# A change to a kernel

A Trainium2 kernel in raw Bass. Each change is traced through the code before it is run; then its result is given, and at the end why.

## The inputs

From the reference program:

~~~python
kernel_name = 'mk_gnn_resnorm_d1_gnn_r32_35d9a3'
~~~

The reference program's inputs, by name, type and shape:

~~~text
x: float32 [3125, 128]
src: int32 [53125]
dst: int32 [53125]
edge_attr_64: float32 [53125, 64]
L0_gnn_W1: float32 [320, 128]
L0_gnn_b1: float32 [128]
L0_gnn_W2: float32 [128, 128]
L0_gnn_b2: float32 [128]
L0_gnn_Wg: float32 [256, 128]
L0_gnn_bg: float32 [128]
L0_gnn_Wt: float32 [256, 128]
L0_gnn_bt: float32 [128]
L0_gnn_gamma: float32 [128]
L0_gnn_beta: float32 [128]
~~~

## The kernel

This version passes the check below. Parts that the changes do not touch are left out, as marked.

~~~python
from contextlib import ExitStack
import numpy as np
import concourse.bass as bass
from concourse import mybir
ALU = mybir.AluOpType
ACT = mybir.ActivationFunctionType
AX = mybir.AxisListType
F32 = mybir.dt.float32
I32 = mybir.dt.int32
F32R = mybir.dt.float32r
BF16 = mybir.dt.bfloat16
F16 = mybir.dt.float16
U16 = mybir.dt.uint16
P = 128
D = 128
# ... lines 16 to 22 left out
CLOSE = 3
# ... lines 24 to 42 left out
def gnn_kernel(nc, x, xT, src_pt, dst_pt, dst_flat, base_tab, open_tab, efT,
# ... lines 44 to 46 left out
    NB, NT, ITERS = shapes(N, dst_pt.shape[1] * P)
    FINAL = ITERS - 1
# ... lines 49 to 52 left out
    LAST = NB - 1
    LAST_S = 1
    NS = 2
# ... lines 56 to 59 left out
    with ExitStack() as ctx:
        def sb(name, shape, dt=F32):
            return ctx.enter_context(nc.sbuf_tensor(name, shape, dt))
        def ps(name, shape):
            return ctx.enter_context(nc.psum_tensor(name, shape, F32))
        def sem(name):
            return ctx.enter_context(nc.semaphore(name))
# ... lines 67 to 70 left out
        x_all = sb("x_all", [P, NB, D])
# ... lines 72 to 84 left out
        beta_bc = sb("beta_bc", [P, D])
# ... lines 86 to 137 left out
        xb = [sb(f"xb{s}", [P, D]) for s in range(NS)]
# ... lines 139 to 141 left out
        mvs = sb("mvs", [P, 2, 2])
# ... lines 143 to 146 left out
        rstd = sb("rstd", [P, 2])
        mv_one = sb("mv_one", [P, 2])
# ... lines 149 to 152 left out
        mv_out = sb("mv_out", [P, 2])
        rstd_out = sb("rstd_out", [P, 1])
        rstd_pair = sb("rstd_pair", [P, 2])
        mv_end = sb("mv_end", [P, 2])
        rstd_end = sb("rstd_end", [P, 1])
# ... lines 158 to 163 left out
        sgath = sb("sgath", [P, 2, D])
        sh = sb("sh", [P, D])
        shift = sb("shift", [P, 1])
        soh = sb("soh", [P, P])
        pre = [ps(f"pre{j}", [P, GT * D]) for j in range(NG)]
        pagg = [ps(f"pagg{r}", [P, 512]) for r in range(SUMS)]
        pnx = ps("pnx", [P, 512])
        pna = ps("pna", [P, 512])
        pflag = pagg[1]
        pfold = pnx
        pxw = pagg[1]
        psrcb = pna[:, KEPT:KEPT + NQ * P // 2]
        px = [pnx, pre[0]]
        pa = [pna, pre[1]]
        turned = [pnx, pna]
        banks = pre + pagg[0:1]
        XCH = 4
        NCH = -(-NB // XCH)
        STORES = ((0, 3), (3, 5), (5, NCH))
        w1s_in = sem("w1s_in")
        w1d_in = sem("w1d_in")
        xT_in = [sem(f"xT_in{c}") for c in range(NCH)]
        tab_in = sem("tab_in")
        wgt_in = sem("wgt_in")
        b1_in = sem("b1_in")
        bc_in = sem("bc_in")
        src_in = sem("src_in")
        win_in = sem("win_in")
        ones_ready = sem("ones_ready")
        iota_ready = sem("iota_ready")
        tab_mm = sem("tab_mm")
        psrc_sb = sem("psrc_sb")
        pdst_sb = sem("pdst_sb")
        psrc_out = sem("psrc_out")
        pdst_out = sem("pdst_out")
        prep = sem("prep")
        PREP = 21
        BASE_COL = 7
        NODE_P = 4
        ids_ready = sem("ids_ready")
# ... lines 204 to 209 stand in the diff
        bad_mm = sem("bad_mm")
        flag_ready = sem("flag_ready")
        vec_zero = sem("vec_zero")
        half = sem("half")
        fold_mm = sem("fold_mm")
        fold_ready = sem("fold_ready")
        edges_in = [sem(f"edges_in{j}") for j in range(NG)]
        window_in = [sem(f"window_in{j}") for j in range(NG)]
        gath_in = [sem(f"gath_in{j}") for j in range(NG)]
        idx_ready = sem("idx_ready")
        srcf_ready = sem("srcf_ready")
        src16_ready = sem("src16_ready")
        src16_out = sem("src16_out")
        srcb_in = sem("srcb_in")
        srcb_kept = sem("srcb_kept")
        part_ready = [sem(f"part_ready{k}") for k in range(PIECES)]
        rest_ready = sem("rest_ready")
        pick_ready = [sem(f"pick_ready{q}") for q in range(NQ)]
        turn_done = sem("turn_done")
        rowsT_ready = sem("rowsT_ready")
        away_ready = sem("away_ready")
        ohT_ready = sem("ohT_ready")
        cnt_kept = sem("cnt_kept")
        vec_split = sem("vec_split")
        bias_in = sem("bias_in")
        cnt_ready = sem("cnt_ready")
        oh_ready = sem("oh_ready")
        pre_done = [sem(f"pre_done{j}") for j in range(NG)]
        sum_done = sem("sum_done")
        h_ready = sem("h_ready")
        zero_ready = sem("zero_ready")
        agg_done = sem("agg_done")
        sums_kept = sem("sums_kept")
        pair_ready = sem("pair_ready")
        shift_done = sem("shift_done")
        added = sem("added")
        root_ready = sem("root_ready")
        power_ready = sem("power_ready")
        passed = sem("passed")
        blk_in = [sem(f"blk_in{s}") for s in range(NS)]
# ... lines 250 to 256 left out
        chain = [sem(f"chain{s}") for s in range(NS)]
# ... lines 258 to 273 left out
        def first(b):
            return isinstance(b, int) and b == 0
        def in_turn(b):
            return (b, 0, b)
        ENDING = (LAST, LAST_S, 0)
        NEWTON = 3
        AT_MOM1 = 4
        AT_RSTD = AT_MOM1 + 2
        AT_APPLY = AT_RSTD + 2 + 3 * NEWTON
        AT_MOM2 = AT_APPLY + 2
        CHAIN = AT_MOM2 + 2
        CHAIN_ONE = CHAIN + 2 + 2 * NEWTON
        ROOT = 1 + 3 * NEWTON
        CLOSING_2 = (LAST - 2) * CHAIN
        CLOSING_1 = CLOSING_2 + CHAIN - ROOT
        def take_waits(eng):
            eng.sem_inc(passed, 1)
        def near(i, j, d):
            up, jj = divmod(j + d, NG)
            ii = i + up if up else i
            if isinstance(ii, int) and not 0 <= ii < ITERS:
                return None
            return ii, jj
        def out_buffer(b):
            return oblk_end[b - (LAST + 1 - OWN)] if isinstance(b, int) and b > LAST - OWN else oblk
        def closed(i, back=0):
            b = i - (LAG + back)
            return None if isinstance(b, int) and b < 0 else b
        def run_iterations(eng, body, between={}):
# ... lines 303 to 306 left out
            with eng.Fori(LAG + 3, FINAL - 1) as i:
                body(i)
            body(FINAL - 1)
            body(FINAL)
        def is_picked(i, j):
            return j in PICKED and (not isinstance(i, int) or OPENING <= i < FINAL)
        def gathers(i, j):
            return PC if is_picked(i, j) else GT
        def gathered(i, j):
            if j not in PICKED:
                return i * (16 * GT) + 16 * GT
            if isinstance(i, int):
# ... lines 319 to 322 left out
        def load_edges(eng, i, j):
            e0 = (i * TILES + j * GT) * P
            eng.dma_start(dstb[DE:P, j, :],
                          dst_flat[0:1, bass.ds(e0, GT * P)].to_broadcast([WIN, GT * P])).then_inc(edges_in[j], 16)
            eng.dma_start(edge_rows(i)[0:DE, j, :], efT[:, bass.ds(e0, GT * P)]).then_inc(edges_in[j], 16)
        def load_base(eng, i, j):
            return eng.value_load(base_i[0:1, bass.ds(i * NG + j, 1)], min_val=0, max_val=N)
        def out_store(eng, b):
            eng.wait_ge(out_ready, b + 1)
            if isinstance(b, int) and b == LAST:
                eng.dma_start(out[b * P:N, :], out_buffer(b)[0:ROWS_LAST, :]).then_inc(out_done, 16)
            else:
                eng.dma_start(out[bass.ds(b * P, P), :], out_buffer(b)[:, :]).then_inc(out_done, 16)
# ... lines 336 to 341 left out
        def _(sp):
# ... lines 343 to 349 left out
            for j in range(NG):
                base = load_base(sp, 0, j)
                sp.dma_start(xw[:, j, :], xT[:, bass.ds(base, WIN)]).then_inc(xw_in, 16)
# ... lines 353 to 363 left out
            def load_rest():
# ... lines 365 to 367 left out
                sp.dma_start(beta_bc[:, :], beta.to_broadcast([P, D])).then_inc(bc_in, 16)
            def load_sources(i):
                if isinstance(i, int) and i == OPENING:
# ... lines 371 to 374 left out
                sp.dma_start(srcb[:, :], src16_d[bass.ds(i, 1), :].to_broadcast([P, NQ * P])).then_inc(srcb_in, 16)
            def block_load(b, s=0):
# ... lines 377 to 379 left out
                sp.dma_start(xT_blk[s][:, :], xT[:, bass.ds(b * P, P)]).then_inc(sent, 16)
                sp.dma_start(x_all[:, bass.ds(b, 1), :].rearrange("p a f -> p (a f)"),
                             x[bass.ds(b * P, P), :]).then_inc(sent, 16)
            def body(i):
                if first(i):
                    return
                for j in range(NG):
# ... lines 387 to 390 left out
                    if not (isinstance(i, int) and i == 1 and j < AHEAD):
                        load_edges(sp, i, j)
                    if isinstance(i, int) and i == 1 and j == 0:
                        sp.wait_ge(pdst_out, 16 * len(STORES))
                    sp.dma_start(win[DE:P, j, :], pdst_d[bass.ds(base, WIN), :]).then_inc(window_in[j], 16)
                    if j == 1 and closed(i, 1) is not None:
# ... lines 397 to 404 left out
            with sp.If(bad_v == 0):
# ... lines 406 to 409 left out
                block_load(LAST - 1)
                block_load(LAST, LAST_S)
                for b in range(LAST - 3, LAST - 1):
                    out_store(sp, b)
                out_store(sp, LAST - 1)
                out_store(sp, LAST)
            with sp.Else():
                load_rest()
                def load_tile(t):
                    if not isinstance(t, int):
                        sp.wait_ge(g_pre, t)
                    sp.dma_start(sef[:, :], efT[:, bass.ds(t * P, P)]).then_inc(g_ef, 16)
                load_tile(0)
                with sp.Fori(1, NT) as t:
                    load_tile(t)
                loop_blocks(sp, block_load)
            sp.wait_ge(out_done, 16 * NB)
        @block.gpsimd
        def _(pool):
            nc.gpsimd.iota(iota_i[:, :], pattern=[[1, P]], base=0, channel_multiplier=0).then_inc(iota_ready, 1)
            nc.gpsimd.iota(node_i[:, :], pattern=[[0, 1]], base=WIN, channel_multiplier=-1).then_inc(iota_ready, 1)
            pool.wait_ge(src_in, 16)
            for j in range(NG):
                for c in range(GT):
                    nc.gpsimd.indirect_dma_start(
                        out=gath[:, j, c, :], out_offset=None, in_=x,
                        in_offset=bass.IndirectOffsetOnAxis(ap=src_i[:, j * GT + c:j * GT + c + 1], axis=0)
                    ).then_inc(gath_in[j], 16)
            pool.wait_ge(flag_ready, 1)
            bad_v = pool.value_load(flag[0:1, 0:1], min_val=0, max_val=3 * P)
            def body(i):
                if first(i):
                    return
                for j in range(NG):
                    if isinstance(i, int) and i == 1:
                        pool.wait_ge(idx_ready, 1)
                        pool.wait_ge(turn_done, j + 1)
                    else:
                        pool.wait_ge(idx_ready, i * NG + (j + 2 - 2 * NG))
                        pool.wait_ge(sum_done, i * NG + (j + 1 - 2 * NG))
                        take_waits(pool)
                    for c in range(gathers(i, j)):
                        nc.gpsimd.indirect_dma_start(
                            out=gath[:, j, c, :], out_offset=None, in_=psrc_d,
                            in_offset=bass.IndirectOffsetOnAxis(ap=idx[:, j, c:c + 1], axis=0)).then_inc(gath_in[j], 16)
            pool.wait_ge(psrc_out, 16 * len(STORES))
            def root(k, y):
                n = 2 if k < 2 else 1
                nc.gpsimd.tensor_tensor(y, var_eps[k][:, 0:n], power[:, 0:n], ALU.pow).then_inc(root_ready, 1)
            with pool.If(bad_v == 0):
                run_iterations(pool, body)
                pool.wait_ge(power_ready, 1)
                pool.wait_ge(chain[0], CLOSING_2 + AT_RSTD + 1)
                root(0, rstd[:, :])
                pool.wait_ge(chain[0], CLOSING_1 + AT_RSTD + 1)
                root(1, rstd_pair[:, :])
                pool.wait_ge(chain[1], AT_RSTD + 1)
                root(3, rstd_end[:, :])
                pool.wait_ge(chain[0], CLOSING_1 + CHAIN - ROOT + 1)
                root(2, rstd_out[:, :])
                pool.wait_ge(chain[1], CHAIN - ROOT + 1)
                root(4, rstd_one[:, :])
            with pool.Else():
                pool.wait_ge(pdst_out, 16 * len(STORES))
                def gather_tile(t):
                    pool.wait_ge(g_idx, t + 1)
                    if not isinstance(t, int):
                        pool.wait_ge(g_sum, t)
                        take_waits(pool)
                    for c, table in enumerate((psrc_d, pdst_d)):
                        nc.gpsimd.indirect_dma_start(
                            out=sgath[:, c, :], out_offset=None, in_=table,
                            in_offset=bass.IndirectOffsetOnAxis(ap=sidx[:, c:c + 1], axis=0)).then_inc(g_gath, 16)
                gather_tile(0)
                with pool.Fori(1, NT) as t:
                    gather_tile(t)
        @block.scalar
        def _(act):
            act.dma_start(src_i[:, :], src_pt).then_inc(src_in, 16)
            act.dma_start(base_i[:, :], base_tab.to_broadcast([P, NBASE])).then_inc(base_in, 16)
            act.dma_start(dst_i[:, :], dst_pt).then_inc(tab_in, 16)
            act.dma_start(open_i[:, :], open_tab.to_broadcast([P, NBASE])).then_inc(tab_in, 16)
            act.wait_ge(ones_ready, 1)
            nc.scalar.activation(sh[:, 0:1], ones[:, 0:1], ACT.Silu).then_inc(half, 1)
            act.wait_ge(src_in, 16)
            nc.scalar.activation(idx[:, :, :], src_i[:, TILES:2 * TILES].rearrange("p (j c) -> p j c", c=GT),
                                 ACT.Copy).then_inc(idx_ready, 1)
            nc.scalar.activation(aggcnt[:, 0, :].rearrange("p (b f) -> p b f", f=P),
                                 ones[:, :].rearrange("p (a f) -> p a f", a=1).to_broadcast([P, NB, P]),
                                 ACT.Copy, scale=0.0).then_inc(zero_ready, 1)
            act.wait_ge(prep, NODE_P)
            nc.scalar.activation(node_ids[:, :, :], iota_f[:, 0:NB].rearrange("p (b a) -> p b a", a=1)
                                 .to_broadcast([P, NB, P]), ACT.Identity, bias=node_p[:, 0:1],
                                 scale=float(P)).then_inc(ids_ready, 1)
            act.wait_ge(xT_in[EDGES_AT], 16)
            for j in range(NG):
                load_edges(act, 0, j)
            def load_weights():
                for dst_ap, src_ap in ((wx[:, 0:D], Wg[0:D, :]), (wx[:, D:2 * D], Wt[0:D, :]),
                                       (wa[:, 0:D], Wg[D:2 * D, :]), (wa[:, D:2 * D], Wt[D:2 * D, :]),
                                       (vec[0:1, 2 * D:3 * D], bg), (vec[0:1, 3 * D:4 * D], bt)):
                    act.dma_start(dst_ap, src_ap).then_inc(wgt_in, 16)
            def halve():
                act.wait_ge(wgt_in, 16 * 8)
                for w in (wx[:, 0:D], wa[:, 0:D], vec[0:1, 2 * D:3 * D]):
# ... lines 515 to 525 left out
            def stage_copy(b, s, m):
                if not first(m):
                    act.wait_ge(node_mm, b)
                nc.scalar.activation(ablk[s][:, :], aggcnt[:, 0, bass.ds(b * P, P)], ACT.Copy).then_inc(ablk_ready, 1)
# ... lines 530 to 539 left out
            def onehot_T(i, j):
                act.wait_ge(edges_in[j], i * 32 + 32)
                nc.scalar.activation(edge_rows(i)[DE:P, j, :], dstb[DE:P, j, :], ACT.Abs,
                                     bias=base_col[DE:P, bass.ds(i * NG + j, 1)]).then_inc(away_ready, 1)
# ... lines 544 to 546 left out
            def next_idx(i, j):
                act.wait_ge(gath_in[j], gathered(i, j))
                nc.scalar.activation(idx[:, j, :], src_i[:, bass.ds(i * TILES + (TILES + j * GT), GT)],
# ... lines 550 to 555 left out
            def keep_sources(i):
                act.wait_ge(srcb_in, i * 16 - 16 * (OPENING - 1))
                if isinstance(i, int) and i == OPENING:
# ... lines 559 to 585 left out
            def body(i):
                for j in range(NG):
                    if not (isinstance(i, int) and (i in (0, FINAL) or i == 1 and j == 0)):
# ... lines 589 to 591 left out
                    if isinstance(i, int) and i == FINAL and j == CLOSE:
                        act.wait_ge(added, i * NG + CLOSE)
                        stage_copy(*in_turn(closed(i)))
                        stage_xg(*in_turn(closed(i)))
                        silu(i, j)
                        keep_sums(i, j)
                        stage_tanh(*in_turn(LAST - 1))
# ... lines 599 to 607 left out
                    if j == 0 and not (isinstance(i, int) and i == 1):
                        onehot_T(*near(i, j, 3))
                    if j == 1 and closed(i, 1) is not None:
                        stage_tanh(*in_turn(closed(i, 1)))
# ... lines 612 to 614 left out
                    if j == 0 and isinstance(i, int) and i == 1:
                        onehot_T(1, 3)
                    if j == 1 and isinstance(i, int) and i == 1:
                        halve()
                    if j == 0 and closed(i, 1) is not None:
                        stage_xg(*in_turn(closed(i, 1)))
                    if j > 0 and near(i, j, 3):
                        onehot_T(*near(i, j, 3))
                    if j == CLOSE and closed(i) is not None:
                        act.wait_ge(added, i * NG + CLOSE)
                        stage_copy(*in_turn(closed(i)))
                    if j == 1 and closed(i, 3) is not None:
                        out_store(act, closed(i, 3))
                    if isinstance(i, int) and i == 2 and j == 1:
# ... lines 629 to 634 left out
            with act.If(bad_v == 0):
# ... lines 636 to 641 left out
                stage_copy(*ENDING)
                stage_xg(*ENDING)
                stage_tanh(*ENDING)
            with act.Else():
# ... lines 646 to 649 left out
                def idx_tile(t):
                    if not isinstance(t, int):
                        act.wait_ge(g_gath, 32 * t)
                    nc.scalar.activation(sidx[:, 0:1], src_i[:, bass.ds(t, 1)], ACT.Copy).then_inc(g_idx_half, 1)
                    nc.scalar.activation(sidx[:, 1:2], dst_i[:, bass.ds(t, 1)], ACT.Copy).then_inc(g_idx, 1)
                    act.wait_ge(g_sum, t + 1)
                    if not isinstance(t, int):
# ... lines 657 to 662 left out
                def stage(b):
                    stage_copy(*in_turn(b))
                    stage_xg(*in_turn(b))
                    stage_tanh(*in_turn(b))
# ... lines 667 to 669 left out
        def _(pe):
# ... lines 671 to 689 left out
            for w, w_in in ((w1s, w1s_in), (w1d, w1d_in)):
                pe.wait_ge(w_in, 16)
                for c in range(NCH):
                    lo, hi = c * XCH, min((c + 1) * XCH, NB)
                    if w is w1s:
# ... lines 695 to 707 left out
                if w is w1s:
# ... lines 709 to 730 left out
            def node_bias(b, s, m):
                if isinstance(b, int):
# ... lines 733 to 737 left out
            def node_agg(b, s, m):
                if isinstance(b, int):
# ... lines 740 to 755 left out
            def open_picks(i, j):
                if isinstance(i, int) and i == OPENING:
# ... lines 758 to 802 left out
            def body(i):
                for j in range(NG):
                    if near(i, j, -1):
                        agg_products(*near(i, j, -1))
                    if j == 0 and closed(i, 1) is not None:
                        node_x(*in_turn(closed(i, 1)))
                        node_bias(*in_turn(closed(i, 1)))
                    if near(i, j, 2) and not first(near(i, j, 2)[0]):
                        pre_products(*near(i, j, 2))
                    if isinstance(i, int) and i == FINAL and j == CLOSE:
                        node_x(*in_turn(LAST - 1))
                        node_x(*ENDING)
                    if near(i, j, -1):
                        shift_sums(*near(i, j, -1))
                    if j == 0 and closed(i, 1) is not None:
# ... lines 818 to 820 left out
                        node_agg(*in_turn(closed(i, 1)))
# ... lines 822 to 825 left out
                    if isinstance(i, int) and i == FINAL and j == CLOSE:
                        idle_products(2, 7)
                    if isinstance(i, int) and i == 1 and j == 2:
                        fold()
            with pe.If(bad_v == 0):
# ... lines 831 to 839 left out
                node_agg(*in_turn(LAST - 1))
                node_bias(*in_turn(LAST - 1))
                agg_products(FINAL, NG - 1)
                shift_sums(FINAL, NG - 1)
                node_agg(*ENDING)
                node_bias(*ENDING)
            with pe.Else():
                pe.wait_ge(pdst_sb, NCH)
                fold()
                def sum_tile(t):
                    pe.wait_ge(g_ef, t * 16 + 16)
                    if not isinstance(t, int):
# ... lines 852 to 864 left out
                def stage(b):
                    node_x(*in_turn(b))
                    node_bias(*in_turn(b))
                    node_agg(*in_turn(b))
                loop_blocks(pe, stage)
        @block.vector
        def _(dve):
# ... lines 872 to 874 left out
            nc.vector.memset(mvs[:, :, :], 1.0).then_inc(prep, 1)
# ... lines 876 to 881 left out
            nc.vector.tensor_scalar(node_p[:, :], node_f[:, :], -1.0, float(WIN + AWAY), ALU.mult, ALU.add).then_inc(prep, 1)
            nc.vector.tensor_scalar(ident[:, :], iota_f[:, :], node_f[:, 0:1], float(WIN), ALU.add,
# ... lines 884 to 891 left out
            nc.vector.tensor_scalar(base_col[:, :], base_f[:, :], -1.0, node_f[:, 0:1], ALU.mult,
                                    ALU.add).then_inc(prep, 1)
            def keep_chunk(n):
# ... lines 895 to 899 left out
                else:
                    b1v = b1_bc[:, :].rearrange("p (a f) -> p a f", a=1).to_broadcast([P, hi - lo, D])
                    nc.vector.tensor_tensor(pst[:, 1, lo:hi, :], bk, b1v, ALU.add).then_inc(pdst_sb, 1)
# ... lines 903 to 924 left out
            nc.vector.tensor_reduce(bad[:, 3:4], bad[:, 0:3], AX.X, ALU.add).then_inc(bad_ready, 1)
# ... lines 926 to 929 left out
            nc.vector.tensor_scalar(src16[:, :], pflag[0:ITERS, P:(1 + NQ) * P], float(AWAY), None,
                                    ALU.add).then_inc(src16_ready, 1)
# ... lines 932 to 937 left out
            nc.vector.tensor_tensor(win[DE:P, :, :], pxw[DE:P, 0:NG * D].rearrange("p (j f) -> p j f", f=D),
                                    b1_bc[DE:P, :].rearrange("p (a f) -> p a f", a=1).to_broadcast([WIN, NG, D]),
                                    ALU.add).then_inc(xw_ready, 1)
            done(5)
            nc.vector.tensor_copy(ident16[:, :], ident[:, :]).then_inc(prep, 1)
            nc.vector.tensor_tensor(pair[:, :], ident[:, 0:WIN], ident[:, WIN:P], ALU.add).then_inc(pair_ready, 1)
            nc.vector.memset(biasw[:, :], 0.0).then_inc(prep, 1)
            for s in range(NS):
                nc.vector.memset(cblk[s][:, :], 0.0).then_inc(prep, 1)
            done(19)
            for row in (HI, LO):
                nc.vector.memset(biasw[row:row + 1, 2 * D:2 * D + 1], 1.0).then_inc(vec_zero, 1)
            for s in range(NS):
                nc.vector.memset(cblk[s][EACH:EACH + PIECES, :], 1.0).then_inc(prep, 1)
            dve.wait_ge(flag_ready, 1)
            bad_v = dve.value_load(flag[0:1, 0:1], min_val=0, max_val=3 * P)
            MAGIC = float(0x5F3759DF - 0x40400000)
            def after(s, m, n, per):
                dve.wait_ge(chain[s], m * per + n)
            def count_rows(b, s, m):
                if not first(m):
                    dve.wait_ge(node_x_mm, b)
                blk = bass.ds(b * P, P)
                nc.vector.tensor_scalar(cblk[s][HI:LO + 1, :], aggcnt[HI:LO + 1, 1, blk], 1.0, None,
                                        ALU.max).then_inc(cnt_ready, 1)
                nc.vector.tensor_scalar(cblk[s][SOME:SOME + PIECES, :], aggcnt[SOME:SOME + PIECES, 1, blk], 0.0, None,
                                        ALU.is_gt).then_inc(cnt_ready, 1)
                dve.wait_ge(cnt_ready, b * 2 + 2)
                nc.vector.scalar_tensor_tensor(out=cblk[s][LO:LO + 1, :], in0=aggcnt[LO:LO + 1, 1, blk], scalar=1.0,
                                               in1=cblk[s][LO:LO + 1, :], op0=ALU.max,
                                               op1=ALU.subtract).then_inc(cblk_ready, 1)
            def split_bias():
                dve.wait_ge(fold_ready, 2)
                nc.vector.tensor_copy(vec_parts[:, 0, :], vec[:, :]).then_inc(vec_split, 1)
                dve.wait_ge(vec_split, 1)
                nc.vector.tensor_tensor(vec_rest[:, :], vec[:, :], vec_parts[:, 0, :],
                                        ALU.subtract).then_inc(vec_split, 1)
                dve.wait_ge(vec_split, 2)
                nc.vector.tensor_copy(vec_parts[:, 1, :], vec_rest[:, :]).then_inc(vec_split, 1)
                dve.wait_ge(vec_split, 3)
                nc.vector.tensor_tensor(vec_parts[:, 2, :], vec_rest[:, :], vec_parts[:, 1, :],
                                        ALU.subtract).then_inc(vec_split, 1)
            def gate_sum(b, s, m, per=CHAIN, less=0):
                dve.wait_ge(xg_ready, b + 1)
                nc.vector.reciprocal(rcp[s][:, :], px[s][:, 2 * D:2 * D + 1]).then_inc(chain[s], 1)
                after(s, m, 1 - less, per)
                dve.wait_ge(node_mm, b + 1)
                if not first(m):
# ... lines 986 to 997 stand in the diff
                xv = x_all[:, bass.ds(b, 1), :].rearrange("p a f -> p (a f)")
                nc.vector.tensor_tensor(diff[s][:, :], xv, th[s][:, D:2 * D], ALU.subtract).then_inc(chain[s], 1)
                if shift:
                    shift_x(b, s, m)
                after(s, m, (2 if shift else 3) - less, per)
                nc.vector.scalar_tensor_tensor(out=mix[s][:, :], in0=th[s][:, 0:D], scalar=1.0, in1=diff[s][:, :],
                                               op0=ALU.add, op1=ALU.mult).then_inc(chain[s], 1)
                after(s, m, AT_MOM1 - less, per)
                nc.vector.scalar_tensor_tensor(out=upd[s][:, :], in0=mix[s][:, :], scalar=0.5,
                                               in1=th[s][:, D:2 * D], op0=ALU.mult, op1=ALU.add).then_inc(upd_ready, 1)
                dve.wait_ge(upd_ready, b + 1)
                nc.vector.bn_stats(stats[s][:, :], upd[s][:, :]).then_inc(chain[s], 1)
                after(s, m, AT_MOM1 + 1 - less, per)
                if not isinstance(b, int):
                    take_waits(dve)
                nc.vector.bn_aggr(mv, stats[s][:, :]).then_inc(chain[s], 1)
            def rsqrt_pair(s, m, per=CHAIN):
                after(s, m, AT_RSTD, per)
                nc.vector.tensor_scalar(nhv[:, :], mvs[:, :, 1], EPS, -0.5, ALU.add, ALU.mult).then_inc(chain[s], 1)
                after(s, m, AT_RSTD + 1, per)
                nc.vector.tensor_scalar(yi[:, :], nhv[:, :].bitcast(I32), -0.5, MAGIC,
                                        ALU.mult, ALU.add).then_inc(chain[s], 1)
                for step in range(NEWTON):
                    y = rstd[:, :] if step else yi[:, :].bitcast(F32)
                    after(s, m, AT_RSTD + 2 + 3 * step, per)
                    nc.vector.tensor_tensor(ysq[:, :], y, y, ALU.mult).then_inc(chain[s], 1)
                    after(s, m, AT_RSTD + 3 + 3 * step, per)
                    nc.vector.tensor_tensor(yst[:, :], ysq[:, :], nhv[:, :], ALU.mult).then_inc(chain[s], 1)
                    after(s, m, AT_RSTD + 4 + 3 * step, per)
                    nc.vector.scalar_tensor_tensor(out=rstd[:, :], in0=yst[:, :], scalar=1.5, in1=y,
                                                   op0=ALU.add, op1=ALU.mult).then_inc(chain[s], 1)
            def add_eps(k, var, s, n):
                after(s, 0, n, CHAIN)
                nc.vector.tensor_scalar(var_eps[k][:, 0:(2 if k < 2 else 1)], var, EPS, None, ALU.add).then_inc(chain[s], 1)
            def scale_in(b, s, m, per=CHAIN, less=0, mean=mvs[:, 0, 0:1]):
# ... lines 1033 to 1042 stand in the diff
                after(s, m, AT_MOM2 + 1 - less, per)
                if not isinstance(b, int):
                    take_waits(dve)
                nc.vector.bn_aggr(mv, stats[s][:, :]).then_inc(chain[s], 1)
            def norm_out(b, s, mv, y):
                if out_buffer(b) is oblk and not first(b):
                    dve.wait_ge(out_done, b * 16)
                nc.vector.tensor_scalar(out_buffer(b)[:, :], ysum[s][:, :], mv, y, ALU.subtract,
                                        ALU.mult).then_inc(out_ready, 1)
            def norm_one(b, s, m, per):
                after(s, m, CHAIN, per)
                nc.vector.tensor_scalar(nhv_one[:, :], mv_one[:, 1:2], EPS, -0.5, ALU.add, ALU.mult).then_inc(chain[s], 1)
                after(s, m, CHAIN + 1, per)
                nc.vector.tensor_scalar(yi_one[:, :], nhv_one[:, :].bitcast(I32), -0.5, MAGIC,
                                        ALU.mult, ALU.add).then_inc(chain[s], 1)
                for step in range(NEWTON):
                    y = rstd_one[:, :] if step else yi_one[:, :].bitcast(F32)
                    after(s, m, CHAIN + 2 + 2 * step, per)
                    nc.vector.scalar_tensor_tensor(out=yst_one[:, :], in0=y, scalar=y, in1=nhv_one[:, :],
                                                   op0=ALU.mult, op1=ALU.mult).then_inc(chain[s], 1)
                    after(s, m, CHAIN + 3 + 2 * step, per)
                    nc.vector.scalar_tensor_tensor(out=rstd_one[:, :], in0=yst_one[:, :], scalar=1.5, in1=y,
                                                   op0=ALU.add, op1=ALU.mult).then_inc(chain[s], 1)
                after(s, m, CHAIN_ONE, per)
                norm_out(b, s, mv_one[:, 0:1], rstd_one[:, :])
            def prepare(i, j):
                if not first(i):
                    dve.wait_ge(agg_done, i * NG + (j + 1 - NG))
                i0 = iota_f[:, 0:WIN].rearrange("p (a w) -> p a w", a=1).to_broadcast([P, GT, WIN])
                r0 = (rel[:, bass.ds(i * TILES + j * GT, GT)].rearrange("p (k a) -> p k a", a=1)
                      .to_broadcast([P, GT, WIN]))
                nc.vector.tensor_tensor(onehot[:, j, :, :], i0, r0, ALU.is_equal).then_inc(oh_ready, 1)
            def add_rows(i, j):
                dve.wait_ge(pre_done[j], i + 1)
                dve.wait_ge(gath_in[j], gathered(i, j))
                z = pre[j][:, 0:gathers(i, j) * D].rearrange("p (c f) -> p c f", f=D)
                nc.vector.tensor_tensor(z, z, gath[:, j, 0:gathers(i, j), :], ALU.add).then_inc(sum_done, 1)
            def pick_sources(i, j, lo, hi):
                q = PICKED.index(j)
                dve.wait_ge(srcb_kept, i - (OPENING - 1))
                row = psrcb[:, q * P // 2:(q + 1) * P // 2].bitcast(U16)
                for b0 in range(lo, hi, SPAN):
                    pk = nc.vector.tensor_tensor(pick[q][:, b0:b0 + SPAN, :],
                                                 row.rearrange("p (a e) -> p a e", a=1)
                                                 .to_broadcast([P, SPAN, P]), node_ids[:, b0:b0 + SPAN, :],
                                                 ALU.is_equal)
                if hi == NB:
                    pk.then_inc(pick_ready[q], 1)
            def add_window(i, j, base):
                dve.wait_ge(shift_done, i * NG + (j + 1))
                if not (first(i) and j == 0):
                    dve.wait_ge(added, i * NG + j)
                w = aggcnt[:, :, bass.ds(base, WIN)]
                nc.vector.tensor_tensor(w, w, pagg[j % SUMS][:, D:D + 2 * WIN]
                                        .rearrange("p (a w) -> p a w", w=WIN), ALU.add).then_inc(added, 1)
            def norm_pair(b):
                rsqrt_pair(0, b)
                if not first(b):
                    after(0, b, AT_APPLY, CHAIN)
                    norm_out(b - 1, 0, mvs[:, 1, 0:1], rstd[:, 1:2])
                scale_in(b, 0, b)
                norm_in(b, 0, b)
            def body(i):
# ... lines 1106 to 1111 stand in the diff
                    if back:
                        base = load_base(dve, *back)
                    if near(i, j, 1) and j < CLOSE and not first(i):
                        prepare(*near(i, j, 1))
                    if isinstance(i, int) and i == 1 and j == 1:
                        third_piece(1).then_inc(part_ready[2], 1)
                    if j == 2 and closed(i, 1) is not None and not (isinstance(i, int) and i == FINAL):
                        norm_pair(closed(i, 1))
                    picks = near(i, j, NG) and is_picked(*near(i, j, NG))
                    if picks:
                        pick_sources(*near(i, j, NG), 0, 2 * SPAN)
                    if back:
                        add_window(*back, base)
                    if j == 0 and closed(i, 1) is not None:
                        gate_sum(*in_turn(closed(i, 1)))
                    if j == CLOSE and closed(i) is not None:
                        dve.wait_ge(added, i * NG + CLOSE)
                        count_rows(*in_turn(closed(i)))
                    if picks:
                        pick_sources(*near(i, j, NG), 2 * SPAN, NB)
                    if near(i, j, 1) and j == CLOSE:
                        prepare(*near(i, j, 1))
                    if j == 3 and closed(i, 1) is not None:
                        moments_out(*in_turn(closed(i, 1)), mvs[:, 1, :])
                    if j == 1 and closed(i, 1) is not None and not (isinstance(i, int) and i == FINAL):
                        mix_in(*in_turn(closed(i, 1)))
            def third_piece(k):
                dve.wait_ge(part_ready[1], k + 1)
                end = NB if k else NB // 2
                for b0 in range(k * (NB // 2), end, FEW):
                    few = slice(b0, min(b0 + FEW, end))
                    last = nc.vector.tensor_tensor(parts[:, 2, few, :], rest[:, few, :], parts[:, 1, few, :],
                                                   ALU.subtract)
# ... lines 1145 to 1160 stand in the diff
                gate_sum(*one, less=ROOT)
# ... lines 1162 to 1185 stand in the diff
                norm_out(LAST, LAST_S, mv_one[:, 0:1], rstd_one[:, :])
            with dve.If(bad_v == 0):
                def take_rest(lo, hi):
                    for b0 in range(lo, hi, FEW):
                        few = slice(b0, min(b0 + FEW, hi))
                        last = nc.vector.tensor_tensor(rest[:, few, :], pst[:, 0, few, :], parts[:, 0, few, :],
                                                       ALU.subtract)
                    last.then_inc(rest_ready, 1)
                rows_back(1)
                for j in range(NG):
                    prepare(0, j)
                rows_back(2)
                dve.wait_ge(part_ready[0], 1)
                dve.wait_ge(tab_mm, 2 * NCH)
                take_rest(0, NB // 2)
                rows_back(3)
                take_rest(NB // 2, NB)
                third_piece(0)
                dve.wait_ge(ids_ready, 1)
                dve.wait_ge(zero_ready, 2)
                run_iterations(dve, body, {2: split_bias})
                close_last()
            with dve.Else():
                def sum_tile(t):
                    dve.wait_ge(g_pre, t + 1)
                    dve.wait_ge(g_gath, t * 32 + 32)
                    if not isinstance(t, int):
                        dve.wait_ge(g_h, t)
                    nc.vector.tensor_tensor(pre[1][:, 0:D], pre[0][:, 0:D], sgath[:, 0, :], ALU.add).then_inc(g_sum0, 1)
                    dve.wait_ge(g_sum0, t + 1)
                    nc.vector.tensor_tensor(pre[1][:, 0:D], pre[1][:, 0:D], sgath[:, 1, :], ALU.add).then_inc(g_sum, 1)
                    if not isinstance(t, int):
                        dve.wait_ge(g_oh, t * NB)
                    nc.vector.tensor_copy(shift[:, :], dst_f[:, bass.ds(t, 1)]).then_inc(g_shift, 1)
                    with dve.Fori(0, NB) as b:
                        dve.wait_ge(g_shift, t * (NB + 1) + b + 1)
                        nc.vector.tensor_scalar(soh[:, :], iota_f[:, :], shift[:, 0:1], None,
                                                ALU.is_equal).then_inc(g_oh, 1)
                        dve.wait_ge(g_oh, t * NB + b + 1)
                        nc.vector.tensor_scalar(shift[:, :], shift[:, :], float(P), None,
                                                ALU.subtract).then_inc(g_shift, 1)
                        dve.wait_ge(g_mm, t * NB + b + 1)
                        w = aggcnt[:, 0:2, bass.ds(b * P, P)]
                        nc.vector.tensor_tensor(w, w, pagg[0][:, 0:2 * P].rearrange("p (a w) -> p a w", a=2),
                                                ALU.add).then_inc(g_added, 1)
# ... lines 1231 to 1236 left out
                def stage(b):
                    count_rows(*in_turn(b))
                    gate_sum(*in_turn(b), CHAIN_ONE)
                    mix_in(*in_turn(b), CHAIN_ONE)
                    rsqrt_pair(0, b, CHAIN_ONE)
                    scale_in(*in_turn(b), CHAIN_ONE)
                    norm_in(*in_turn(b), CHAIN_ONE)
                    moments_out(*in_turn(b), mv_one[:, :], CHAIN_ONE)
                    norm_one(*in_turn(b), CHAIN_ONE)
                loop_blocks(dve, stage)
def kernel(x, src, dst, edge_attr_64, L0_gnn_W1, L0_gnn_b1, L0_gnn_W2, L0_gnn_b2, L0_gnn_Wg, L0_gnn_bg,
# ... lines 1248 to 1257 left out
    opened = np.array([[P * max(i - LAG + (j >= CLOSE), 0) for j in range(NG)] for i in range(iters)], np.int32)
# ... lines 1259 to 1274 left out
~~~

## The check

Each version is built for the chip and then run in the instruction-level simulator with its race detector on. The run must end, and the outputs must be finite and agree with the reference within bounds. A version can fail by a data race, a semaphore race, a deadlock, NaN or inf, wrong values, a read of memory that it has not written, or a refusal by the build. The simulator fills memory that was never written with NaN and refuses most reads of bytes that still belong to an earlier tile. The race detector takes semaphore waits and drains, with what follows from them, as order. Queue order serves between TensorE's matmuls and transposes, except in the row-tile case below; on another engine it does not order a compute instruction's write after an earlier compute instruction's read, whatever the distance. It also counts as data races, when nothing orders them, two engines on one PSUM bank and 32-partition quadrant, reads included; two matmuls from different row tiles of one tiling mode into one bank and quadrant; and two Pool instructions in which different Q7 cores both read or both write the same 16 partitions, the cores being counted from each operand's start partition. A wait on an engine's compute instruction covers its earlier compute instructions. Most reads of SBUF or PSUM bytes last written under another tensor's name are refused, padding included.

## Change 1, to the kernel above

~~~diff
--- before.py
+++ after.py
@@ -204,6 +204,8 @@
         PREP_IDENT = 5
         base_in = sem("base_in")
         xw_in = sem("xw_in")
+        xb_early = sem("xb_early")
+        xb_last = [sb(f"xb_last{r}", [P, D]) for r in range(2)]
         xw_mm = sem("xw_mm")
         xw_ready = sem("xw_ready")
         bad_ready = sem("bad_ready")
@@ -986,12 +988,17 @@
                     dve.wait_ge(th_ready, b)
                 nc.vector.scalar_tensor_tensor(out=gt[s][:, :], in0=pa[s][:, 0:2 * D], scalar=rcp[s][:, :],
                                                in1=xg[s][:, :], op0=ALU.mult, op1=ALU.add).then_inc(gt_ready, 1)
-            def shift_x(b, s, m):
+            def shift_x(b, s, m, to=None):
                 dve.wait_ge(blk_in[s], m * 32 + 32)
                 if isinstance(b, int):
                     dve.wait_ge(bc_in, 32)
-                nc.vector.tensor_tensor(xb[s][:, :], x_all[:, bass.ds(b, 1), :].rearrange("p a f -> p (a f)"),
-                                        beta_bc[:, :], ALU.add).then_inc(chain[s], 1)
+                shifted = nc.vector.tensor_tensor(xb[s][:, :] if to is None else to[:, :],
+                                                  x_all[:, bass.ds(b, 1), :].rearrange("p a f -> p (a f)"),
+                                                  beta_bc[:, :], ALU.add)
+                if to is None:
+                    shifted.then_inc(chain[s], 1)
+                else:
+                    shifted.then_inc(xb_early, 1)
             def mix_in(b, s, m, per=CHAIN, shift=True, less=0, mv=mvs[:, 0, :]):
                 dve.wait_ge(th_ready, b + 1)
                 dve.wait_ge(blk_in[s], m * 32 + 32)
@@ -1033,10 +1040,13 @@
                 after(s, m, AT_APPLY - less, per)
                 nc.vector.scalar_tensor_tensor(out=scaled[s][:, :], in0=upd[s][:, :], scalar=mean,
                                                in1=gamma_bc[:, :], op0=ALU.subtract, op1=ALU.mult).then_inc(chain[s], 1)
-            def norm_in(b, s, m, per=CHAIN, less=0, y=rstd[:, 0:1]):
+            def norm_in(b, s, m, per=CHAIN, less=0, y=rstd[:, 0:1], xb_from=None):
                 after(s, m, AT_APPLY + 1 - less, per)
+                if xb_from is not None:
+                    dve.wait_ge(xb_early, 2)
                 nc.vector.scalar_tensor_tensor(out=ysum[s][:, :], in0=scaled[s][:, :], scalar=y,
-                                               in1=xb[s][:, :], op0=ALU.mult, op1=ALU.add).then_inc(chain[s], 1)
+                                               in1=(xb[s] if xb_from is None else xb_from)[:, :], op0=ALU.mult,
+                                               op1=ALU.add).then_inc(chain[s], 1)
             def moments_out(b, s, m, mv, per=CHAIN, less=0):
                 after(s, m, AT_MOM2 - less, per)
                 nc.vector.bn_stats(stats[s][:, :], ysum[s][:, :]).then_inc(chain[s], 1)
@@ -1106,6 +1116,9 @@
                 for j in range(NG):
                     if isinstance(i, int) and i == FINAL and j == CLOSE:
                         return
+                    if isinstance(i, int) and i == FINAL and j == CLOSE - 1:
+                        mix_in(*in_turn(LAST - 2))
+                        add_eps(0, mvs[:, :, 1], 0, CLOSING_2 + AT_RSTD)
                     if not first(i):
                         add_rows(i, j)
                     back = near(i, j, -1)
@@ -1145,16 +1158,16 @@
                 return last
             def close_last():
                 two, one = in_turn(LAST - 2), in_turn(LAST - 1)
-                mix_in(*two)
-                add_eps(0, mvs[:, :, 1], 0, CLOSING_2 + AT_RSTD)
+                scale_in(*two, less=ROOT)
+                shift_x(*one, to=xb_last[0])
+                shift_x(*ENDING, to=xb_last[1])
                 add_window(FINAL, CLOSE - 1, load_base(dve, FINAL, CLOSE - 1))
                 base = load_base(dve, FINAL, NG - 1)
+                dve.wait_ge(root_ready, 1)
+                norm_out(LAST - 3, 0, mvs[:, 1, 0:1], rstd[:, 1:2])
                 dve.wait_ge(added, FINAL * NG + CLOSE)
                 count_rows(*one)
-                scale_in(*two, less=ROOT)
                 add_rows(FINAL, NG - 1)
-                dve.wait_ge(root_ready, 1)
-                norm_out(LAST - 3, 0, mvs[:, 1, 0:1], rstd[:, 1:2])
                 dve.wait_ge(out_ready, LAST - 2)
                 norm_in(*two, less=ROOT)
                 moments_out(*two, mvs[:, 1, :], less=ROOT)
@@ -1162,24 +1175,23 @@
                 add_window(FINAL, NG - 1, base)
                 dve.wait_ge(added, ITERS * NG)
                 count_rows(*ENDING)
-                mix_in(*one, less=ROOT)
-                add_eps(1, mvs[:, :, 1], 0, CLOSING_1 + AT_RSTD)
-                scale_in(*one, less=2 * ROOT)
+                mix_in(*one, less=ROOT + 1, shift=False)
+                add_eps(1, mvs[:, :, 1], 0, CLOSING_1 + AT_RSTD - 1)
+                scale_in(*one, less=2 * ROOT + 1)
                 gate_sum(*ENDING)
-                shift_x(*ENDING)
                 dve.wait_ge(root_ready, 2)
                 norm_out(LAST - 2, 0, mvs[:, 1, 0:1], rstd_pair[:, 1:2])
                 dve.wait_ge(out_ready, LAST - 1)
-                norm_in(*one, less=2 * ROOT, y=rstd_pair[:, 0:1])
-                mix_in(*ENDING, shift=False, mv=mv_end[:, :])
-                add_eps(3, mv_end[:, 1:2], LAST_S, AT_RSTD)
-                scale_in(*ENDING, less=ROOT, mean=mv_end[:, 0:1])
-                moments_out(*one, mv_out[:, :], less=2 * ROOT)
-                add_eps(2, mv_out[:, 1:2], 0, CLOSING_1 + CHAIN - ROOT)
+                norm_in(*one, less=2 * ROOT + 1, y=rstd_pair[:, 0:1], xb_from=xb_last[0])
+                mix_in(*ENDING, shift=False, mv=mv_end[:, :], less=1)
+                add_eps(3, mv_end[:, 1:2], LAST_S, AT_RSTD - 1)
+                scale_in(*ENDING, less=ROOT + 1, mean=mv_end[:, 0:1])
+                moments_out(*one, mv_out[:, :], less=2 * ROOT + 1)
+                add_eps(2, mv_out[:, 1:2], 0, CLOSING_1 + CHAIN - ROOT - 1)
                 dve.wait_ge(root_ready, 3)
-                norm_in(*ENDING, less=ROOT, y=rstd_end[:, :])
-                moments_out(*ENDING, mv_one[:, :], less=ROOT)
-                add_eps(4, mv_one[:, 1:2], LAST_S, CHAIN - ROOT)
+                norm_in(*ENDING, less=ROOT + 1, y=rstd_end[:, :], xb_from=xb_last[1])
+                moments_out(*ENDING, mv_one[:, :], less=ROOT + 1)
+                add_eps(4, mv_one[:, 1:2], LAST_S, CHAIN - ROOT - 1)
                 dve.wait_ge(root_ready, 4)
                 norm_out(LAST - 1, 0, mv_out[:, 0:1], rstd_out[:, :])
                 dve.wait_ge(root_ready, 5)
~~~

### Trace

1. The hunks, in order.
- Hunk 1 adds the semaphore `xb_early` and two SBUF tensors `xb_last[0..1]` of [128, 128] fp32 (512 bytes per partition each).
- Hunk 2 gives `shift_x` a destination `to`. With it, the increment goes to `xb_early` instead of `chain[s]`.
- Hunk 3 gives `norm_in` an `xb_from`, with a wait for `xb_early` at 2.
- Hunk 4 moves `mix_in` of block LAST-2 and `add_eps(0, ...)` into the vector `body` at i = FINAL, j = CLOSE - 1.
- Hunk 5 reorders the start of `close_last`: `scale_in(*two)`, two early shifts, and an earlier `norm_out(LAST - 3, ...)`.
- Hunk 6 changes the `less` offsets and the `add_eps` counts for blocks LAST-1 and LAST. No hunk touches the Pool block.

2. Constants. NEWTON = 3, AT_MOM1 = 4, AT_RSTD = 6, AT_APPLY = 6 + 2 + 9 = 17, AT_MOM2 = 19, CHAIN = 21, ROOT = 10. CLOSING_2 = (LAST-2)·21 and CLOSING_1 = CLOSING_2 + 11. A regular block counts 1 for the reciprocal, 3 in `mix_in` (diff, shift, mix), 2 for its statistics (6), 11 for the root (17), 2 for scale and norm (19), and 2 moments (21). This matches CHAIN.

3. New tensors. Who writes `xb_last` before `norm_in` reads it? `shift_x(*one, to=xb_last[0])` and `shift_x(*ENDING, to=xb_last[1])` write all 128 columns under those names. `dve.wait_ge(xb_early, 2)` covers both, since they are its only two increments. The operands are SBUF fp32 at partition 0, so the two-input quadrant rule in the Trainium skill's VectorE page is kept. Closed by that wait.

4. The moved `mix_in(LAST-2)`. Does it precede its inputs? `gate_sum(*in_turn(closed(i, 1)))` was issued at j = 0 of FINAL. The old call was for the same `two`, which must directly follow that gate_sum. `mix_in` still waits `th_ready` at b + 1 and `blk_in[s]`. ScalarE issues that `stage_tanh` at j = 1 of FINAL, ahead of the work for j = 2, so no cycle shows in the printed lines. The hidden body of `stage_tanh` cannot be checked. chain[0] goes from CLOSING_2 + 1 to + 6. `add_eps(0, ...)` waits + 6 and makes + 7. Pool's `CLOSING_2 + AT_RSTD + 1` is + 7, which is met.

5. Block LAST-2 in `close_last`. `scale_in(*two, less=ROOT)` waits 17 - 10 = + 7 and makes + 8. `norm_in` waits + 8 and makes + 9, reading `xb[0]`, which the moved `mix_in` filled with its default shift. `moments_out` waits + 9 and makes + 10 and + 11. The moments go into `mvs[:, 1, :]`, which `norm_out(LAST - 3, ...)` reads. `norm_in` also overwrites `ysum[0]`, which that `norm_out` reads. The retained `dve.wait_ge(out_ready, LAST - 2)` stands between them. The earlier position of `norm_out` stays behind `dve.wait_ge(root_ready, 1)`. Closed.

6. The early shifts wait for `blk_in[0]` at (LAST-1)·32 + 32 and `blk_in[1]` at 32. The `block_load(LAST - 1)` and `block_load(LAST, LAST_S)` calls supply those. The waits inside `block_load` are left out, so whether those loads depend on later vector work cannot be settled here. The shifts read separate rows of `x_all` and write only the new tensors, so they overwrite nothing old.

7. Block LAST-1, in values above CLOSING_1.
- `gate_sum(*one, less=ROOT)` makes + 1.
- `mix_in(*one, less=ROOT + 1, shift=False)`: diff makes + 2. The next wait is 21 + 3 - 11 = 13 above CLOSING_2, which is + 2. Mix makes + 3, `bn_stats` + 4, `bn_aggr` + 5. Their waits + 3 and + 4 agree.
- `add_eps(1, ...)` waits AT_RSTD - 1 = + 5 and makes + 6.
- `scale_in(*one, less=2 * ROOT + 1)` waits 21 + 17 - 21 - 11 = + 6 and makes + 7.
- `norm_in` waits + 7 and makes + 8.
- `moments_out` waits + 8, then + 9, and makes + 9 and + 10.
- `add_eps(2, ...)` waits CHAIN - ROOT - 1 = + 10 and makes + 11.

All the vector engine's own waits are consistent with one increment fewer.

8. Does Pool's second wait still open? `pool.wait_ge(chain[0], CLOSING_1 + AT_RSTD + 1)` needs + 7. `add_eps(1, ...)` now leaves only + 6, but `scale_in(*one)` makes + 7 before the vector engine reaches `dve.wait_ge(root_ready, 2)`. Pool opens one instruction late, after `var_eps[1]` is written, so this is neither a race nor a hang.

9. Pool's third wait, `pool.wait_ge(chain[1], AT_RSTD + 1)`, needs 7. chain[1] for ENDING runs: reciprocal 1, diff 2, mix 3, statistics 4 and 5, `add_eps(3, ...)` 6, `scale_in(*ENDING, less=ROOT + 1)` 7. The `mix_in` waits with less = 1 are 2, 3 and 4, and that `scale_in` waits 17 - 11 = 6. All agree. Pool opens at 7, `root(3, ...)` runs, and root_ready reaches 3.

10. Pool's fourth wait is `pool.wait_ge(chain[0], CLOSING_1 + CHAIN - ROOT + 1)`: CLOSING_1 + 12. Can anything bring chain[0] from + 11 to + 12? After `add_eps(2, ...)` the vector engine issues `norm_in`, `moments_out` and `add_eps(4, ...)`, all for ENDING on chain[1], and then `norm_out` calls, which increment `out_ready`. No chain[0] increment remains. Before the change the shift of block LAST-1 supplied the twelfth, inside `mix_in`; it now goes to `xb_early`.

11. Follow the block. The vector engine passes `dve.wait_ge(root_ready, 3)`. `norm_in(*ENDING, ...)` waits 18 - 11 = 7 and makes 8, the moments make 9 and 10, and `add_eps(4, ...)` waits 10 and makes 11. Then it stops at `dve.wait_ge(root_ready, 4)`. The fourth root is `root(2, rstd_out[:, :])`, behind Pool's wait for CLOSING_1 + 12. Pool waits for the vector engine and the vector engine for Pool. SyncE also stays on `out_done`, because blocks LAST-1 and LAST never raise `out_ready`.

12. Pool's last wait, `chain[1]` at CHAIN - ROOT + 1 = 12, has the same shortfall: its total is 11. It lies behind the first stuck wait.

13. Could a race come first? `rstd_pair` and `rstd_end` are written by Pool after chain waits and read after `root_ready` waits of 2 and 3. `mvs[:, 0, :]` is rewritten for LAST-1 after the scale of LAST-2 has been waited for through the chain. Nothing printed fails ahead of the hang.

14. The shortfall is arithmetic, independent of schedule, and lies on the normal path. The forecast is a hang at Pool's fourth root, with the vector engine held at `root_ready` 4.

Verdict before the run: it deadlocks (chance of passing: 3 in 100).

### Result

The version deadlocked.

~~~text
DeadlockException: Deadlock detected!
simulate(): machine quiescent with 9 timeline(s) still parked — deadlock:
  Core 0: DVE waits for PL, PL waits for DVE.
  The program has branches, so an instruction said to be still to come may never run.
  Core 0: DVE is stuck at I-5192 (TensorScalarPtr, kernel.py:1060): root_ready (Sem181) is 3 and must be >= 4. PL I-1263 (TensorTensor, kernel.py:460) would add 1, but PL is stuck at it; 1 more instruction would add to it.
  Core 0: PL is stuck at I-1263 (TensorTensor, kernel.py:460): chain0 (Sem193) is 484 and must be >= 485. DVE I-5297 (Reciprocal, kernel.py:984) would add 1, but comes 47 instructions after I-5192, where DVE is stuck; 86 more instructions would add to it.
  Core 0: ACT is stuck at I-5619 (EventSemaphore, just after kernel.py:335): barrier_Pool_Activation_PE_DVE_SP_release (Sem97) is 0 and must be >= 1. PL I-5628 (EventSemaphore) would add 4, but comes 21 instructions after I-1263, where PL is stuck.
  Core 0: PE is stuck at I-5621 (EventSemaphore, just after kernel.py:746): barrier_Pool_Activation_PE_DVE_SP_release (Sem97) is 0 and must be >= 1. PL I-5628 (EventSemaphore) would add 4, but comes 21 instructions after I-1263, where PL is stuck.
  Core 0: SP is stuck at I-735 (DMACopy, kernel.py:337): out_ready (Sem196) is 23
~~~

## Trying a fix

Step 10 found this: PL's line shows chain0 at 484, needing 485; step 11 explains DVE's root_ready 3 against 4. SP's line is cut. Pool's thresholds must drop by one; steps 8, 9 and 12 locate the other three waits with the same slip.

~~~diff
--- before.py
+++ after.py
@@ -464,11 +464,11 @@
                 pool.wait_ge(chain[0], CLOSING_2 + AT_RSTD + 1)
                 root(0, rstd[:, :])
-                pool.wait_ge(chain[0], CLOSING_1 + AT_RSTD + 1)
+                pool.wait_ge(chain[0], CLOSING_1 + AT_RSTD)
                 root(1, rstd_pair[:, :])
-                pool.wait_ge(chain[1], AT_RSTD + 1)
+                pool.wait_ge(chain[1], AT_RSTD)
                 root(3, rstd_end[:, :])
-                pool.wait_ge(chain[0], CLOSING_1 + CHAIN - ROOT + 1)
+                pool.wait_ge(chain[0], CLOSING_1 + CHAIN - ROOT)
                 root(2, rstd_out[:, :])
-                pool.wait_ge(chain[1], CHAIN - ROOT + 1)
+                pool.wait_ge(chain[1], CHAIN - ROOT)
                 root(4, rstd_one[:, :])
             with pool.Else():
~~~

Each of the four waits now equals the count that its own `add_eps` leaves: CLOSING_1 + 6, 6, CLOSING_1 + 11 and 11. Each still covers the write of `var_eps`, and later increments of that semaphore wait for the same count first. Roots 4 and 5 can run, which frees the last two stores. The remaining risk is a race or wrong value in the tail that the hang kept from running; the printed waits there look complete. Chance of passing: 92 in 100.

The patched version passed the check.

The pass confirms that the lowered counts are reached and that the tail behind the hang is free of races and wrong values under the check; it was not run on a chip. The patch cures the fault, adds no order and keeps every part of the change. The first two lowered waits were already met before the patch, so no run tested a need for them; the fourth was not tested alone.

## Why change 1 failed

By the kernel's own arithmetic, a wait for at least a count opens only if the increments that can still arrive reach it. Before the change, the shift inside `mix_in` for LAST-1 and `shift_x(*ENDING)` supplied the increments that Pool's absolute counts assumed. A chip would hang too (not run): the Trainium skill's page on hangs names unsatisfiable semaphore waits as a cause.

The trace in hindsight. Step 10 decided it, and the run confirmed its count. Step 11 then closed the cycle at `root_ready`, also confirmed.

Step 11 is false where it says "SyncE also stays on `out_done`". The message has SP held on `out_ready` at 23; `out_store(sp, LAST - 1)` waits for LAST = 24, ahead of the `out_done` wait.

Steps 4 and 6 left doubts on the hidden `stage_tanh` and `block_load` lines; the run got past the moved `mix_in` and the early shifts, so neither blocked. Step 12's second shortfall, 11 against 12, is real by count but lay behind the first; the patched version lowers that wait to 11.

To carry over. When a change moves an increment from a shared semaphore to another one, recount every absolute wait on the old semaphore, including those of engines whose blocks the diff does not touch, against the last increment that can still reach it.
